# A change to a kernel

A Trainium2 kernel in raw Bass. Each change is traced through the code before it is run; then its result is given, and at the end why.

## The inputs

From the reference program:

~~~python
kernel_name = 'mk_gnn_preln_d2_gnn_r64_c13e15'
~~~

The reference program's inputs, by name, type and shape:

~~~text
x: float32 [100000, 32]
src: int32 [25000]
dst: int32 [25000]
edge_attr_3: float32 [25000, 3]
edge_weight: float32 [25000]
L0_gnn_w1: float32 [1, 64]
L0_gnn_b1: float32 [64]
L0_gnn_w2: float32 [64, 384]
L0_gnn_b2: float32 [384]
L1_gnn_w: float32 [4, 32, 32]
L1_gnn_fc_w: float32 [1, 64]
L1_gnn_fc_b: float32 [1]
L1_gnn_bias: float32 [32]
~~~

## The kernel

This version passes the check below. Parts that the changes do not touch are left out, as marked.

~~~python
from contextlib import ExitStack
from math import sqrt
import numpy as np
import concourse.bass as bass
from concourse import mybir
P = 128
F32 = mybir.dt.float32
I32 = mybir.dt.int32
ALU = mybir.AluOpType
ACT = mybir.ActivationFunctionType
AX = mybir.AxisListType
NODES = 100000
EDGES = 25000
FEAT = 32
MUL = 8
# ... lines 16 to 18 left out
COLS = -(-EDGES // P)
GROUP = 14
HALF = GROUP // 2
CHUNKS = COLS // GROUP
SLOTS = P * COLS
# ... lines 24 to 28 left out
DMA = 16
GATHERED = DMA * GROUP
W16 = 2 * MUL
# ... lines 32 to 75 left out
SORT_PLAN, SORT_STEPS, SORT_END, SORT_TURNS = sort_plan()
def graph_layers(nc, x, src, dst, attr, ew, w1, b1, w2, b2, w, fcw, fcb, bias, eye, posn, flips, out):
    assert CHUNKS * GROUP == COLS and CHUNKS % 2 == 0 and FILLS % 2 == 0 and FILLS < CHUNKS
    with ExitStack() as ctx:
        def sb(name, shape, dt=F32):
            return ctx.enter_context(nc.sbuf_tensor(name, shape, dt))
        def sem(name):
            return ctx.enter_context(nc.semaphore(name))
        nodes1 = nc.dram_tensor("nodes1", [NODES + SLOTS, FEAT], F32).ap()
# ... lines 85 to 88 left out
        ident = sb("ident", [P, P])
        pos = sb("pos", [P, COLS])
        flip = sb("flip", [P, 9])
        eps = sb("eps", [P, 1])
        ones32 = sb("ones32", [P, FEAT])
# ... lines 94 to 113 left out
        src_f = sb("src_f", [P, COLS])
        dst_f = sb("dst_f", [P, COLS])
        dst_ext = sb("dst_ext", [P, COLS + 2])
        idx_src = sb("idx_src", [P, COLS], I32)
# ... lines 118 to 123 stand in the diff
        distT = sb("distT", [P, 2, P])
        stage = sb("stage", [P, 2, 2, GROUP], I32)
        rowring = sb("rowring", [P, 2, GROUP, FEAT])
        def carver(arena):
            at = [0]
            def carve(shape, parts=P):
                n = int(np.prod(shape))
                names = "abcd"[:len(shape)]
                flat = arena[0:parts, at[0]:at[0] + n]
                at[0] += n
# ... lines 134 to 139 stand in the diff
        xc = carve([2, GROUP, FEAT])
        sq = carve([2, GROUP, FEAT])
        h0 = carve([2, GROUP, FEAT])
        z = carve([2, GROUP, W16])
        V = carve([2, GROUP, W16 * 3]).rearrange("p b t (w o) -> p b t w o", o=3)
        f1e = carve([2, GROUP, MUL * 5]).rearrange("p b t (v o) -> p b t v o", o=5)
        crs = carve([3, GROUP, MUL * 3]).rearrange("p b t (v o) -> p b t v o", o=3)
        carve = carver(arena0)
# ... lines 148 to 152 left out
        arena1 = sb("arena1", [P, 4 * GROUP * P])
        carve = carver(arena1)
        hidden = carve([2, GROUP * P], HIDDEN + 1)
        distb = carve([2, GROUP * P], HIDDEN)
        carve = carver(arena1)
        lxc = carve([2 * GROUP, FEAT])
# ... lines 159 to 164 stand in the diff
        vsq = prods[:, 0:3 * COLS].rearrange("p (c o) -> p c o", o=3)
        vn = prods[:, 3 * COLS:6 * COLS].rearrange("p (k c) -> p k c", k=3)
        record = prods[:, 0:RECORD * COLS].rearrange("p (c k) -> p c k", k=RECORD)
        fill = prods[0:FILL_P, 0:2 * FILL_ROWS * FEAT].rearrange("p (b n) -> p b n", b=2)
        mean = sb("mean", [P, 2, 2 * GROUP])
        lsum = sb("lsum", [P, 2, 2 * GROUP])
        vsum = sb("vsum", [P, 2, 2 * GROUP])
# ... lines 172 to 178 stand in the diff
        chain = sb("chain", [FEAT, P + 1])
        pairs = sb("pairs", [P, 2, 2, SORT_COLS])
        skey, spay = pairs[:, :, 0], pairs[:, :, 1]
        gt = sb("gt", [P, P])
        dpay = sb("dpay", [P, P])
        key_ext = sb("key_ext", [P, COLS + 2])
        pay = sb("pay", [P, COLS])
        idx_dst_s = sb("idx_dst_s", [P, COLS], I32)
        idx_out = sb("idx_out", [P, COLS], I32)
        more = sb("more", [P, COLS])
        negopen = sb("negopen", [P, 2, COLS])
        before = sb("before", [1, 1])
        unsorted = sb("unsorted", [P, 1])
        unsorted_1 = sb("unsorted_1", [1, 1])
# ... lines 193 to 199 stand in the diff
        ends = sb("ends", [P, 4, HEADS])
        endT = sb("endT", [HEADS, 2, P])
# ... lines 202 to 204 left out
        psR = ctx.enter_context(nc.psum_tensor("psR", [P, 2, 512], F32))
        psT = ctx.enter_context(nc.psum_tensor("psT", [P, 512], F32))
        psX = ctx.enter_context(nc.psum_tensor("psX", [P, 512], F32))
        prefilled, edges_in, weights_in, copied = map(sem, ("prefilled", "edges_in", "weights_in", "copied"))
        floats, edge_vals = map(sem, ("floats", "edge_vals"))
        before_out, r_record_out, r_record_there = map(sem, ("before_out", "r_record_out", "r_record_there"))
# ... lines 211 to 214 left out
        r_in = [sem("r_in0"), sem("r_in1")]
        prep, acts = sem("prep"), sem("acts")
        vsq_done, vnorm, vstd, idx_src_ready = map(sem, ("vsq_done", "vnorm", "vstd", "idx_src_ready"))
        w2_ready, lweights = sem("w2_ready"), sem("lweights")
        dist_turned, dist_copied, dist_stored = map(sem, ("dist_turned", "dist_copied", "dist_stored"))
        pool_turn, staged = sem("pool_turn"), sem("staged")
        x_in = [sem("x_in0"), sem("x_in1")]
        summed, meaned, centered, squared, varsummed, stded, rstded, normed = map(
            sem, ("summed", "meaned", "centered", "squared", "varsummed", "stded", "rstded", "normed"))
        spread, dotp, dotted, crossed, vectored = map(sem, ("spread", "dotp", "dotted", "crossed", "vectored"))
# ... lines 225 to 232 stand in the diff
            sem, ("sorting", "sort_turned", "sorted_out", "srcorder_in", "idx_ready"))
        l_in = [sem("l_in0"), sem("l_in1")]
        l_summed, l_meaned, l_centered, l_squared, l_varsummed, l_stded, l_rstded, l_normed = map(
            sem, ("l_summed", "l_meaned", "l_centered", "l_squared", "l_varsummed", "l_stded", "l_rstded",
                  "l_normed"))
        l_saved, l_based, l_turned, l_hT, l_logits, l_biased, l_logged = map(
            sem, ("l_saved", "l_based", "l_turned", "l_hT", "l_logits", "l_biased", "l_logged"))
        fill_in = [sem("fill_in0"), sem("fill_in1")]
        fill_added = sem("fill_added")
        fill_out = [sem("fill_out0"), sem("fill_out1")]
        s_turned, s_exp, joining, shifted = map(sem, ("s_turned", "s_exp", "joining", "shifted"))
        weighed, m_turned, m_wT, m_mixed, m_out = map(sem, ("weighed", "m_turned", "m_wT", "m_mixed", "m_out"))
        out_rows = sem("out_rows")
        out_done = [sem("out_done0"), sem("out_done1")]
        TABLE_PART = 800 // (CHUNKS // 2 - 2)
        last_rows = (P - 1) * COLS
        tail = EDGES - last_rows
        def windows(a, start, n):
            return bass.AP(tensor=a.tensor, offset=start, ap=[[COLS, n], [1, COLS + 2]])
        def chunk_cols(n):
            return bass.ds(n * GROUP, GROUP)
        class Steps:
            def __init__(self, eng, s, base=0):
                self.eng, self.s, self.n = eng, s, base
            def do(self, ins):
                ins.then_inc(self.s, 1)
                self.n += 1
            def settle(self):
                self.eng.wait_ge(self.s, self.n)
            def link(self, ins):
                self.do(ins)
                self.settle()
        def bc(ap, axis, n):
            a = ap.unsqueeze(axis)
            shape = list(a.shape)
            shape[axis] = n
            return a.broadcast_to(shape)
        block = ctx.enter_context(nc.Block())
        @block.sync
        def _(sp):
# ... lines 273 to 301 left out
            def sorted_pairs(stored, loaded, ext, payload):
                sp.dma_start(key_pad[1:1 + P * SORT_COLS].rearrange("(p c) -> p c", c=SORT_COLS),
                             skey[:, SORT_END]).then_inc(stored, DMA)
                sp.dma_start(pay_dram.rearrange("(p c) -> p c", c=SORT_COLS), spay[:, SORT_END]
                             ).then_inc(stored, DMA)
                sp.wait_ge(stored, 2 * DMA)
                sp.dma_start(ext, windows(key_pad, 0, P)).then_inc(loaded, DMA)
                sp.dma_start(payload, pay_dram[0:SLOTS].rearrange("(p c) -> p c", c=COLS)).then_inc(loaded, DMA)
                sp.wait_ge(loaded, 2 * DMA)
            sp.wait_ge(flagged, 1)
            with sp.If(sp.value_load(flag[:], min_val=0, max_val=1) > 0):
# ... lines 313 to 317 left out
                sp.sem_inc(r_record_there, 1)
# ... lines 319 to 322 left out
            def dist_load(n, b):
                if not isinstance(n, int) or n >= 2:
                    sp.wait_ge(hid_ready, n - 1)
                sp.dma_start(distb[:, b], dist_row[chunk_cols(n)].rearrange("c p -> (c p)")
# ... lines 327 to 332 stand in the diff
                dist_load(2 * i, 0)
                dist_load(2 * i + 1, 1)
                part = bass.ds((i - 1) * TABLE_PART, TABLE_PART)
                sp.dma_start(table[part], nodes0[part]).then_inc(copied, DMA)
            dist_load(CHUNKS - 2, 0)
# ... lines 338 to 345 stand in the diff
            def fill_load(m, b):
                sp.dma_start(fill[:, b], rows_in[:, bass.ds(m * width, width)]).then_inc(fill_in[b], DMA)
# ... lines 348 to 357 stand in the diff
                for b in range(2):
                    fill_store(2 * i + b, b)
                    sp.wait_ge(fill_out[b], DMA * (i + 1))
                    fill_load(2 * i + 2 + b, b)
            for b in range(2):
                fill_store(FILLS - 2 + b, b)
# ... lines 364 to 369 stand in the diff
            pool.memset(dst_ext_i[:], NODES).then_inc(prefilled, 1)
            pool.memset(dist[:], 0.0).then_inc(prefilled, 1)
# ... lines 372 to 378 left out
            bound = pool.to_reg(NODES - 1)
# ... lines 380 to 386 left out
            with pool.If(pool.value_load(flag[:], min_val=0, max_val=1) > 0):
# ... lines 388 to 406 left out
                for b in range(2):
                    pool.wait_ge(r_in[b], GATHERED * CHUNKS // 2)
            pool.wait_ge(idx_src_ready, 1)
# ... lines 410 to 416 stand in the diff
                    pool.indirect_dma_start(xring[:, b, t], None, x,
                                            bass.IndirectOffsetOnAxis(ap=stage[:, b, 0, t:t + 1], axis=0)
                                            ).then_inc(x_in[b], DMA)
            gather_x(0, 0, 0)
            gather_x(1, 1, 0)
            with pool.Fori(1, CHUNKS // 2) as i:
                gather_x(2 * i, 0, i)
                gather_x(2 * i + 1, 1, i)
            pool.wait_ge(copied, (CHUNKS // 2 - 1) * DMA)
            for b in range(2):
                pool.wait_ge(x_in[b], GATHERED * CHUNKS // 2)
            pool.wait_ge(idx_ready, 1)
            def add_rows(n, b):
                stages(n, CHUNKS, (b, 0, idx_dst))
                pool.wait_ge(rows_ready, n + 1)
                pool.sem_inc(pool_turn, 1)
                for t in range(GROUP):
                    pool.indirect_dma_start(nodes1, bass.IndirectOffsetOnAxis(ap=stage[:, b, 0, t:t + 1], axis=0),
                                            rowring[:, b, t], None, compute_op=ALU.add).then_inc(rows_out[b], DMA)
            def add_rows_again(n, b, rounds):
                pool.wait_ge(rows_out[b], GATHERED * rounds)
                pool.sem_inc(pool_turn, 1)
# ... lines 439 to 441 left out
            with pool.Fori(1, CHUNKS // 2) as i:
                add_rows_again(2 * i, 0, i)
# ... lines 444 to 452 stand in the diff
                    pool.wait_ge(l_centered, n - 1)
                    pool.wait_ge(l_based, n - 1)
                pool.sem_inc(pool_turn, 1)
# ... lines 456 to 470 left out
            def put_rows(n, b):
                stages(n, 4 * CHUNKS, (b, 0, idx_out))
                pool.wait_ge(out_rows, n + 1)
                pool.sem_inc(pool_turn, 1)
                for t in range(GROUP):
                    pool.indirect_dma_start(out, bass.IndirectOffsetOnAxis(ap=stage[:, b, 0, t:t + 1], axis=0),
                                            rowring[:, b, t], None, bounds_check=bound, oob_is_err=False
                                            ).then_inc(out_done[b], DMA)
            def put_rows_again(n, b, rounds):
                pool.wait_ge(out_done[b], GATHERED * rounds)
                pool.sem_inc(pool_turn, 1)
                put_rows(n, b)
            put_rows(0, 0)
            put_rows(1, 1)
# ... lines 485 to 490 stand in the diff
            act.activation(vsq, vec[:], ACT.Square).then_inc(vsq_done, 1)
# ... lines 492 to 494 left out
            act.activation(distT[0:98], psT[0:98, 0:2 * P].rearrange("p (j c) -> p j c", j=2), ACT.Copy
# ... lines 496 to 501 stand in the diff
                if late:
                    act.wait_ge(radial_ready, (n - 1) * GROUP)
                act.activation(hidden[0:HIDDEN, b], distb[:, b], ACT.Relu, bias=b1c[:], scale=w1c[:]
                               ).then_inc(hid_ready, 1)
                act.wait_ge(centered, n + 1)
                act.activation(sq[:, b], xc[:, b], ACT.Square).then_inc(squared, 1)
                act.wait_ge(varsummed, n + 1)
                act.activation(std[:, b, 0:GROUP], vsum[:, b, 0:GROUP], ACT.Sqrt, bias=eps[:], scale=1.0 / FEAT
                               ).then_inc(stded, 1)
                act.wait_ge(normed, n + 1)
                if late:
                    act.wait_ge(prod_done, (n - 1) * GROUP)
                f1 = h0[:, b, :, MUL:].rearrange("p t (v o) -> p t v o", o=3)
                act.activation(f1e[:, b, :, :, 0:3], f1, ACT.Copy)
# ... lines 516 to 537 stand in the diff
                act.wait_ge(l_varsummed, n + 1)
                act.activation(std[:, b], vsum[:, b], ACT.Sqrt, bias=eps[:], scale=1.0 / FEAT).then_inc(l_stded, 1)
                act.wait_ge(l_normed, n + 1)
                act.sem_inc(act_turn, 1)
                act.activation(hd[:, chunk_cols(n)], lh[:, b, GROUP:], ACT.Copy).then_inc(l_saved, 1)
# ... lines 543 to 556 left out
            def mix_chunk(n, b):
                for g in range(4):
                    width = P * min(4, GROUP - 4 * g)
                    act.wait_ge(m_turned, n * 4 + g + 1)
                    if g >= 2 or not isinstance(n, int) or n >= 1:
# ... lines 562 to 570 stand in the diff
                mix_chunk(2 * i, 0)
                mix_chunk(2 * i + 1, 1)
        @block.tensor
        def _(pe):
            pe.wait_ge(weights_in, 15 * DMA)
            pe.wait_ge(compared, 1)
            pe.transpose(psT[0:1, 0:P], unsorted[:], ident[:]).then_inc(flag_turned, 1)
            def sort_turns(steps_done, turned):
                for steps, half in SORT_TURNS:
                    pe.wait_ge(steps_done, steps)
                    for k in range(4):
                        part = (skey if k < 2 else spay)[:, half, (k % 2) * P:(k % 2 + 1) * P]
                        turn = pe.transpose(psX[:, k * P:(k + 1) * P], part, ident[:])
                    turn.then_inc(turned, 1)
            pe.wait_ge(flagged, 1)
            with pe.If(pe.value_load(flag[:], min_val=0, max_val=1) > 0):
                sort_turns(r_sorting, r_sort_turned)
            pe.wait_ge(idx_src_ready, 1)
# ... lines 589 to 594 stand in the diff
            def radial(n, b, h, t):
                k = h * HALF + t
                if k == 0:
                    pe.wait_ge(hid_ready, n + 1)
                if not isinstance(n, int) or n * GROUP + k >= 4:
# ... lines 600 to 616 left out
            def layer0_chunk(n, b):
                for h in range(2):
                    for t in range(HALF):
                        radial(n, b, h, t)
                        if not isinstance(n, int) or 2 * n + h >= 1:
                            reduce(2 * n + h - 1, 1 - h, t)
            layer0_chunk(0, 0)
            layer0_chunk(1, 1)
            with pe.Fori(1, CHUNKS // 2) as i:
                layer0_chunk(2 * i, 0)
                layer0_chunk(2 * i + 1, 1)
# ... lines 628 to 640 stand in the diff
                pe.wait_ge(l_normed, n + 1)
                def turn(g):
                    if g >= 2 or not isinstance(n, int) or n >= 1:
# ... lines 644 to 704 left out
        def _(dve):
            st = Steps(dve, prep)
            TT, TS, STT = dve.tensor_tensor, dve.tensor_scalar, dve.scalar_tensor_tensor
            def late(n, first=2):
                return not isinstance(n, int) or n >= first
# ... lines 710 to 721 left out
            def sort_pairs(so, turned):
                half = turns = 0
                for kind, arg in SORT_PLAN:
                    key, load = skey[:, half], spay[:, half]
# ... lines 726 to 795 left out
            st.link(TS(w2t[:], block_of(3, 3)[:, 2], K_112I, None, ALU.mult))
            STT(m23[:, 0:MUL], block_of(3, 3)[:, 0], K_110, w2t[:], ALU.mult, ALU.add).then_inc(w2_ready, 1)
            dve.wait_ge(vsq_done, 1)
            dve.tensor_reduce(vn[:, 0], vsq, AX.X, ALU.add).then_inc(vnorm, 1)
            dve.wait_ge(vstd, 1)
# ... lines 801 to 833 stand in the diff
                if late(n, 1):
                    dve.wait_ge(reduced, 2 * n + h - 1)
                for t in range(HALF):
                    k = h * HALF + t
                    bank = (b * GROUP + k) % 4
                    dve.wait_ge(radial_ready, n * GROUP + k + 1)
                    TT(prodA[:, h, t], psM[:, bank, 0:NA].rearrange("p (w u) -> p w u", u=W16),
                       bc(z[:, b, k], 2, W16), ALU.mult)
# ... lines 842 to 906 stand in the diff
            st.link(TS(wstk[:], wstk_raw[:], 1.0 / HEADS, None, ALU.mult))
            st.link(dve.tensor_reduce(u_all[:], wmul[:], AX.X, ALU.add))
            for k in range(2):
                for t in range(4):
# ... lines 911 to 935 stand in the diff
            def layer1_chunk(n, b, rounds, filling):
                dve.wait_ge(l_in[b], 2 * GATHERED * rounds)
                dve.tensor_reduce(lsum[:, b], lring[:, b], AX.X, ALU.add).then_inc(l_summed, 1)
                dve.wait_ge(l_summed, n + 1)
                TS(mean[:, b], lsum[:, b], 1.0 / FEAT, None, ALU.mult).then_inc(l_meaned, 1)
                dve.wait_ge(l_meaned, n + 1)
                TT(lxc, lring[:, b], bc(mean[:, b], 2, FEAT), ALU.subtract).then_inc(l_centered, 1)
                TT(xsb[:, chunk_cols(n)], lring[:, b, 0:GROUP], bc(bias_b[:], 1, GROUP), ALU.add).then_inc(l_based, 1)
                if filling:
                    rows = fill[:, b].rearrange("p (r d) -> p r d", d=FEAT)
# ... lines 946 to 971 left out
            def both_ways(step, data, mask_l, mask_r, open_l, open_r, start, op0, op1):
                for h in range(HEADS):
                    dve.tensor_tensor_scan(left[:, :, h], mask_l, data[:, :, h], start, op0, op1)
                for h in range(HEADS):
                    scan = dve.tensor_tensor_scan(right[:, ::-1, h], mask_r[:, ::-1], data[:, ::-1, h],
# ... lines 977 to 1007 left out
            add_join(1, openR[:], ALU.mult, ALU.add)
            st.link(dve.reciprocal(right, left))
            st.link(TT(prob, prob, right, ALU.mult))
            def weigh(n, b):
                if late(n):
# ... lines 1013 to 1035 stand in the diff
    eye = np.eye(P, dtype=np.float32)
    posn = (NODES + np.arange(SLOTS)).reshape(P, COLS).astype(np.float32)
# ... lines 1038 to 1054 left out
~~~

## The check

Each version is built for the chip and then run in the instruction-level simulator with its race detector on. The run must end, and the outputs must be finite and agree with the reference within bounds. A version can fail by a data race, a semaphore race, a deadlock, NaN or inf, wrong values, a read of memory that it has not written, or a refusal by the build. The simulator fills memory that was never written with NaN and refuses most reads of bytes that still belong to an earlier tile.

## Change 1, to the kernel above

~~~diff
--- before.py
+++ after.py
@@ -118,6 +118,7 @@
         idx_dst = sb("idx_dst", [P, COLS], I32)
         idx_tmp = sb("idx_tmp", [P, COLS])
         r5 = sb("r5", [P, COLS, 5])
+        same_d = sb("same_d", [P, COLS])
         same = sb("same", [P, COLS])
         last = sb("last", [P, COLS])
         opened = sb("opened", [P, COLS])
@@ -134,6 +135,11 @@
                 return flat.rearrange(f"p ({' '.join(names)}) -> p {' '.join(names)}",
                                       **dict(zip(names, shape)))
             return carve
+        class Sums:
+            def __init__(self, parts):
+                self.flat = parts
+                self.terms, self.run, self.mask = (
+                    a.rearrange("p b (f t) -> p b f t", f=FEAT) for a in parts)
         arena0 = sb("arena0", [P, 7504])
         carve = carver(arena0)
         xring = carve([2, GROUP, FEAT])
@@ -159,6 +165,9 @@
         lsq = carve([2 * GROUP, FEAT])
         lh = carve([2, 2 * GROUP, FEAT])
         weighted = carve([2, GROUP, P])
+        carve = carver(arena1)
+        sums1 = Sums([carve([2, FEAT * GROUP]) for _ in range(3)])
+        picks = carve([FEAT, GROUP])
         prods = sb("prods", [P, 2 * HALF * (NA + 3 * NB)])
         prodA = prods[:, 0:2 * HALF * NA].rearrange("p (h t w u) -> p h t w u", h=2, t=HALF, w=W16)
         prodB = prods[:, 2 * HALF * NA:].rearrange("p (h t w u) -> p h t w u", h=2, t=HALF, w=W16)
@@ -172,7 +181,9 @@
         std = sb("std", [P, 2, 2 * GROUP])
         rstd = sb("rstd", [P, 2, 2 * GROUP])
         qr = sb("qr", [P, 2, HALF, MUL, 3])
-        msg = sb("msg", [P, COLS, FEAT])
+        hd = sb("hd", [P, COLS, FEAT])
+        carve = carver(hd[:].rearrange("p c f -> p (c f)"))
+        sums0 = Sums([carve([2, FEAT * GROUP]) for _ in range(3)])
         carry = sb("carry", [P, FEAT])
         openrep = sb("openrep", [P, FEAT])
         openT = sb("openT", [FEAT, P])
@@ -193,7 +204,13 @@
         flag = sb("flag", [1, 1], I32)
         record_ring = sb("record_ring", [P, 2, GROUP, RECORD])
         xsb = sb("xsb", [P, COLS, FEAT])
-        hd = msg
+        x_src = xsb
+        lend = sb("lend", [P, FEAT])
+        ends_in = sb("ends_in", [P, COLS])
+        crosses = sb("crosses", [P, 2])
+        idx_carry = sb("idx_carry", [P, 2], I32)
+        picked = sb("picked", [P, FEAT])
+        held = sb("held", [P, FEAT])
         lgt = sb("lgt", [P, GROUP * HEADS])
         negs = sb("negs", [P, 2, COLS])
         openR = sb("openR", [P, COLS])
@@ -225,8 +242,11 @@
         dist_bc = [sem("dist_bc0"), sem("dist_bc1")]
         hid_ready, radial_ready, prod_done, preadded, reduced, q_done, posted = map(
             sem, ("hid_ready", "radial_ready", "prod_done", "preadded", "reduced", "q_done", "posted"))
-        scanned, ends_turned, chained, carried, fixed = map(
-            sem, ("scanned", "ends_turned", "chained", "carried", "fixed"))
+        x_saved = sem("x_saved")
+        masked, joined, summed_up = ([sem(f"{n}{k}") for k in range(2)] for n in ("masked", "joined", "summed_up"))
+        ended, ends_turned, chained, carried = map(sem, ("ended", "ends_turned", "chained", "carried"))
+        carry_out = [sem("carry_out0"), sem("carry_out1")]
+        multiplied, picking, holding = map(sem, ("multiplied", "picking", "holding"))
         act_turn, rows_ready = sem("act_turn"), sem("rows_ready")
         rows_out = [sem("rows_out0"), sem("rows_out1")]
         sorting, sort_turned, sorted_out, srcorder_in, idx_ready = map(
@@ -327,6 +347,8 @@
                              .partition_broadcast(HIDDEN)).then_inc(dist_bc[b], DMA)
             dist_load(0, 0)
             dist_load(1, 1)
+            sp.wait_ge(sorting, SORT_STEPS)
+            sorted_pairs(sorted_out, srcorder_in, key_ext[:], pay[:])
             table = nodes1[0:NODES].rearrange("(a b) d -> a (b d)", a=800)
             nodes0 = x.rearrange("(a b) d -> a (b d)", a=800)
             with sp.Fori(1, CHUNKS // 2 - 1) as i:
@@ -338,8 +360,6 @@
             dist_load(CHUNKS - 1, 1)
             sp.dma_start(nodes1[NODES:NODES + SLOTS].rearrange("(a b) d -> a (b d)", a=784),
                          x[0:SLOTS].rearrange("(a b) d -> a (b d)", a=784)).then_inc(copied, DMA)
-            sp.wait_ge(sorting, SORT_STEPS)
-            sorted_pairs(sorted_out, srcorder_in, key_ext[:], pay[:])
             rows_in = nodes1[0:NODES].rearrange("(p r) d -> p (r d)", p=FILL_P)
             rows_to = out.rearrange("(p r) d -> p (r d)", p=FILL_P)
             width = FILL_ROWS * FEAT
@@ -348,10 +368,7 @@
             def fill_store(m, b):
                 sp.wait_ge(fill_added, m + 1)
                 sp.dma_start(rows_to[:, bass.ds(m * width, width)], fill[:, b]).then_inc(fill_out[b], DMA)
-            for b in range(2):
-                sp.wait_ge(rows_out[b], GATHERED * CHUNKS // 2)
-            sp.wait_ge(posted, 2 * CHUNKS)
-            sp.wait_ge(reduced, 2 * CHUNKS)
+            sp.wait_ge(carry_out[0], DMA)
             fill_load(0, 0)
             fill_load(1, 1)
             with sp.Fori(0, FILLS // 2 - 1) as i:
@@ -364,6 +381,7 @@
             for b in range(2):
                 sp.wait_ge(fill_out[b], DMA * FILLS // 2)
                 sp.wait_ge(out_done[b], GATHERED * CHUNKS // 2)
+            sp.wait_ge(carry_out[1], DMA)
         @block.gpsimd
         def _(pool):
             pool.memset(src_i[:], NODES).then_inc(prefilled, 1)
@@ -410,7 +428,7 @@
             def gather_x(n, b, rounds):
                 if not isinstance(n, int) or n >= 2:
                     pool.wait_ge(x_in[b], GATHERED * rounds)
-                    pool.wait_ge(centered, n - 1)
+                    pool.wait_ge(x_saved, n - 1)
                 pool.sem_inc(pool_turn, 1)
                 stages(n, 0, (b, 0, idx_src))
                 for t in range(GROUP):
@@ -444,9 +462,11 @@
                 add_rows_again(2 * i + 1, 1, i)
             for b in range(2):
                 pool.wait_ge(rows_out[b], GATHERED * CHUNKS // 2)
+            pool.wait_ge(carried, 1)
+            pool.indirect_dma_start(nodes1, bass.IndirectOffsetOnAxis(ap=idx_carry[:, 0:1], axis=0), carry[:],
+                                    None, compute_op=ALU.add).then_inc(carry_out[0], DMA)
+            pool.wait_ge(carry_out[0], DMA)
             pool.wait_ge(idx_ready, 3)
-            pool.wait_ge(posted, 2 * CHUNKS)
-            pool.wait_ge(spread, CHUNKS)
             def gather_l(n, b, rounds):
                 if not isinstance(n, int) or n >= 2:
                     pool.wait_ge(l_in[b], 2 * GATHERED * rounds)
@@ -485,6 +505,9 @@
             with pool.Fori(1, CHUNKS // 2) as i:
                 put_rows_again(2 * i, 0, i)
                 put_rows_again(2 * i + 1, 1, i)
+            pool.wait_ge(holding, CHUNKS + 1)
+            pool.indirect_dma_start(out, bass.IndirectOffsetOnAxis(ap=idx_carry[:, 1:2], axis=0), held[:], None,
+                                    bounds_check=bound, oob_is_err=False).then_inc(carry_out[1], DMA)
         @block.scalar
         def _(act):
             act.wait_ge(idx_src_ready, 1)
@@ -496,6 +519,22 @@
                            ).then_inc(dist_copied, 1)
             act.wait_ge(weights_in, 15 * DMA)
             act.wait_ge(prefilled, 5)
+            def save_x(n, b, rounds):
+                act.wait_ge(x_in[b], GATHERED * rounds)
+                act.sem_inc(act_turn, 1)
+                act.activation(x_src[:, chunk_cols(n)], xring[:, b], ACT.Copy).then_inc(x_saved, 1)
+            def spread_mask(layer, sums, same, n, b):
+                if not isinstance(n, int) or n >= 2:
+                    act.wait_ge(summed_up[layer], n - 1)
+                    act.sem_inc(act_turn, 1)
+                act.activation(sums.mask[:, b, :, 1:], bc(same[:, bass.ds(n * GROUP + 1, GROUP - 1)], 1, FEAT),
+                               ACT.Copy).then_inc(masked[layer], 1)
+            def sum_rows(n, b, rounds):
+                if not isinstance(rounds, int) or rounds > 0:
+                    act.wait_ge(rows_out[b], GATHERED * rounds)
+                act.wait_ge(summed_up[0], n + 1)
+                act.activation(rowring[:, b], sums0.run[:, b].rearrange("p f t -> p t f"), ACT.Copy
+                               ).then_inc(rows_ready, 1)
             def layer0_chunk(n, b, rounds):
                 late = not isinstance(n, int) or n >= 2
                 act.wait_ge(dist_bc[b], DMA * rounds)
@@ -516,22 +555,23 @@
                 act.activation(f1e[:, b, :, :, 3:5], f1[:, :, :, 0:2], ACT.Copy)
                 act.activation(z[:, b, :, 0:MUL], h0[:, b, :, 0:MUL], ACT.Copy)
                 act.activation(V[:, b, :, 0:MUL], f1, ACT.Copy).then_inc(spread, 1)
+                if late:
+                    sum_rows(n - 2, b, rounds - 2)
+                spread_mask(0, sums0, same_d, n, b)
+            for n in range(CHUNKS - 2):
+                save_x(n, n % 2, n // 2 + 1)
+            act.wait_ge(idx_ready, 1)
             layer0_chunk(0, 0, 1)
+            save_x(CHUNKS - 2, 0, CHUNKS // 2)
             layer0_chunk(1, 1, 1)
-            with act.Fori(1, CHUNKS // 2) as i:
+            save_x(CHUNKS - 1, 1, CHUNKS // 2)
+            layer0_chunk(2, 0, 2)
+            layer0_chunk(3, 1, 2)
+            with act.Fori(2, CHUNKS // 2) as i:
                 layer0_chunk(2 * i, 0, i + 1)
                 layer0_chunk(2 * i + 1, 1, i + 1)
-            act.wait_ge(fixed, 1)
-            def rows(n, b, rounds):
-                if not isinstance(n, int) or n >= 2:
-                    act.wait_ge(rows_out[b], GATHERED * rounds)
-                    act.sem_inc(act_turn, 1)
-                act.activation(rowring[:, b], msg[:, chunk_cols(n)], ACT.Copy).then_inc(rows_ready, 1)
-            rows(0, 0, 0)
-            rows(1, 1, 0)
-            with act.Fori(1, CHUNKS // 2) as i:
-                rows(2 * i, 0, i)
-                rows(2 * i + 1, 1, i)
+            sum_rows(CHUNKS - 2, 0, CHUNKS // 2 - 1)
+            sum_rows(CHUNKS - 1, 1, CHUNKS // 2 - 1)
             def layer1_chunk(n, b):
                 act.wait_ge(l_centered, n + 1)
                 act.activation(lsq, lxc, ACT.Square).then_inc(l_squared, 1)
@@ -562,9 +602,12 @@
                         act.wait_ge(m_mixed, n * 4 + g - 1)
                     act.activation(wT[:, g % 2, 0:width], psM[:, g, 0:width], ACT.Copy).then_inc(m_wT, 1)
                 act.wait_ge(m_mixed, n * 4 + 4)
-                act.sem_inc(act_turn, 1)
-                act.activation(msg[:, chunk_cols(n)], psR[:, b, 0:GROUP * FEAT].rearrange("p (t f) -> p t f", f=FEAT),
+                if not isinstance(n, int) or n >= 2:
+                    act.wait_ge(summed_up[1], n - 1)
+                act.activation(sums1.terms[:, b], psR[:, b, 0:GROUP * FEAT].rearrange("p (t f) -> p f t", f=FEAT),
                                ACT.Copy).then_inc(m_out, 1)
+                spread_mask(1, sums1, same, n, b)
+            act.wait_ge(weighed, 1)
             mix_chunk(0, 0)
             mix_chunk(1, 1)
             with act.Fori(1, CHUNKS // 2) as i:
@@ -589,6 +632,7 @@
             for j in range(2):
                 turn = pe.transpose(psT[0:98, j * P:(j + 1) * P], dist[:, 98 * j:98 * j + 98], ident[:])
             turn.then_inc(dist_turned, 1)
+            sort_turns(sorting, sort_turned)
             pe.wait_ge(w2_ready, 1)
             pe.wait_ge(prefilled, 6)
             STEPS24 = [24 * t // HALF for t in range(HALF + 1)]
@@ -628,13 +672,12 @@
             for t in range(HALF):
                 reduce(2 * CHUNKS - 1, 1, t)
             def join_runs(step):
-                pe.wait_ge(scanned, step + 1)
-                pe.transpose(psT[0:FEAT, 0:P], msg[:, COLS - 1, :], ident[:])
+                pe.wait_ge(ended, step + 1)
+                pe.transpose(psT[0:FEAT, 0:P], lend[:], ident[:])
                 pe.transpose(psT[0:FEAT, P:2 * P], openrep[:], ident[:]).then_inc(ends_turned, 1)
                 pe.wait_ge(chained, step + 1)
                 pe.transpose(psT[:, 2 * P:2 * P + FEAT], chain[:, 0:P], ident[0:FEAT, 0:FEAT]).then_inc(ends_turned, 1)
             join_runs(0)
-            sort_turns(sorting, sort_turned)
             pe.wait_ge(lweights, 1)
             def logits_chunk(n, b):
                 starts = (0, 4, 8, GROUP - 4)
@@ -801,33 +844,59 @@
             st.link(dve.reciprocal(vn[:, 2], vn[:, 1]))
             st.do(TT(r5[:, :, 0:2], vec[:, :, 1:3], bc(vn[:, 2], 2, 2), ALU.mult))
             st.link(TT(r5[:, :, 2:5], vec[:], bc(vn[:, 2], 2, 3), ALU.mult))
-            def center(n, b, rounds):
-                dve.wait_ge(x_in[b], GATHERED * rounds)
-                dve.tensor_reduce(lsum[:, b, 0:GROUP], xring[:, b], AX.X, ALU.add).then_inc(summed, 1)
+            def segments(ext, same, last, opened):
+                TT(same, ext[:, 1:COLS + 1], ext[:, 0:COLS], ALU.is_equal)
+                st.link(TT(last, ext[:, 1:COLS + 1], ext[:, 2:], ALU.not_equal))
+                st.link(dve.tensor_tensor_scan(opened, same, same, 1.0, ALU.mult, ALU.mult))
+            segments(dst_ext, same_d[:], last[:], opened[:])
+            TT(idx_tmp[:], dst_f[:], pos[:], ALU.subtract)
+            TT(ends_in[:], opened[:], last[:], ALU.mult)
+            st.link(TS(openrep[:], ones32[:], opened[:, COLS - 1:], None, ALU.mult))
+            st.do(dve.tensor_reduce(crosses[:, 0:1], ends_in[:], AX.X, ALU.max))
+            st.link(TT(idx_tmp[:], idx_tmp[:], last[:], ALU.mult))
+            TT(idx_dst[:], idx_tmp[:], pos[:], ALU.add).then_inc(idx_ready, 1)
+            st.link(TT(picked[:, 0:1], dst_f[:, 0:1], pos[:, 0:1], ALU.subtract))
+            st.do(STT(idx_carry[:, 0:1], picked[:, 0:1], crosses[:, 0:1], pos[:, 0:1], ALU.mult, ALU.add))
+            st.do(dve.memset(sums0.mask[:, :, :, 0:1], 0.0))
+            so = Steps(dve, sorting)
+            so.do(dve.tensor_copy(skey[:, 0, 0:COLS], src_f[:]))
+            so.do(dve.memset(skey[:, 0, COLS:], float(NODES)))
+            so.do(dve.tensor_copy(spay[:, 0, 0:COLS], dst_f[:]))
+            so.do(dve.memset(spay[:, 0, COLS:], float(NODES)))
+            sort_pairs(so, sort_turned)
+            def row_sums(n, b):
+                dve.tensor_reduce(lsum[:, b, 0:GROUP], x_src[:, chunk_cols(n)], AX.X, ALU.add).then_inc(summed, 1)
+            def row_means(n, b):
                 dve.wait_ge(summed, n + 1)
                 TS(mean[:, b, 0:GROUP], lsum[:, b, 0:GROUP], 1.0 / FEAT, None, ALU.mult).then_inc(meaned, 1)
+            def center(n, b):
                 dve.wait_ge(meaned, n + 1)
-                TT(xc[:, b], xring[:, b], bc(mean[:, b, 0:GROUP], 2, FEAT), ALU.subtract).then_inc(centered, 1)
+                TT(xc[:, b], x_src[:, chunk_cols(n)], bc(mean[:, b, 0:GROUP], 2, FEAT), ALU.subtract
+                   ).then_inc(centered, 1)
             def deviate(n, b):
                 dve.wait_ge(squared, n + 1)
                 dve.tensor_reduce(vsum[:, b, 0:GROUP], sq[:, b], AX.X, ALU.add).then_inc(varsummed, 1)
-            def operands(n, b):
+            def invert(n, b):
                 dve.wait_ge(stded, n + 1)
                 dve.reciprocal(rstd[:, b, 0:GROUP], std[:, b, 0:GROUP]).then_inc(rstded, 1)
+            def norm(n, b):
                 dve.wait_ge(rstded, n + 1)
                 STT(h0[:, b], xc[:, b], 0.0, bc(rstd[:, b, 0:GROUP], 2, FEAT), ALU.max, ALU.mult).then_inc(normed, 1)
+            def dot(n, b):
                 dve.wait_ge(normed, n + 1)
                 f1 = h0[:, b, :, MUL:].rearrange("p t (v o) -> p t v o", o=3)
-                r = r5[:, chunk_cols(n)]
-                TT(crs[:, 2], f1, bc(r[:, :, 0:3], 2, MUL), ALU.mult).then_inc(dotp, 1)
+                TT(crs[:, 2], f1, bc(r5[:, chunk_cols(n), 0:3], 2, MUL), ALU.mult).then_inc(dotp, 1)
+            def cross(n, b):
                 dve.wait_ge(spread, n + 1)
-                TT(crs[:, 0], f1e[:, b, :, :, 2:5], bc(r[:, :, 1:4], 2, MUL), ALU.mult)
-                TT(crs[:, 1], f1e[:, b, :, :, 1:4], bc(r[:, :, 2:5], 2, MUL), ALU.mult).then_inc(crossed, 1)
+                TT(crs[:, 0], f1e[:, b, :, :, 2:5], bc(r5[:, chunk_cols(n), 1:4], 2, MUL), ALU.mult)
+                TT(crs[:, 1], f1e[:, b, :, :, 1:4], bc(r5[:, chunk_cols(n), 2:5], 2, MUL), ALU.mult
+                   ).then_inc(crossed, 1)
+            def operands(n, b):
                 dve.wait_ge(dotp, n + 1)
                 dve.tensor_reduce(z[:, b, :, MUL:], crs[:, 2], AX.X, ALU.add).then_inc(dotted, 1)
                 dve.wait_ge(crossed, n + 1)
                 TT(V[:, b, :, MUL:], crs[:, 0], crs[:, 1], ALU.subtract).then_inc(vectored, 1)
-            def products(n, b, h):
+            def products(n, b, h, between=()):
                 if h == 0:
                     dve.wait_ge(dotted, n + 1)
                     dve.wait_ge(vectored, n + 1)
@@ -842,65 +911,77 @@
                     TT(prodB[:, h, t].rearrange("p w (u o) -> p w u o", o=3),
                        bc(psM[:, bank, NA:RADIAL].rearrange("p (w u) -> p w u", u=MUL), 3, 3),
                        bc(V[:, b, k], 2, MUL), ALU.mult).then_inc(prod_done, 1)
+                    if t < len(between) and between[t]:
+                        between[t]()
                 dve.wait_ge(prod_done, n * GROUP + h * HALF + HALF)
                 TT(prodB[:, h, :, 0:MUL], prodB[:, h, :, 0:MUL], prodB[:, h, :, MUL:], ALU.add).then_inc(preadded, 1)
-            def post(n, h):
+            def post(n, b, h):
                 dve.wait_ge(reduced, 2 * n + h + 1)
                 cols = bass.ds(n * GROUP + h * HALF, HALF)
+                terms = sums0.terms[:, b, :, h * HALF:(h + 1) * HALF]
                 a = psR[:, h, 0:HALF * W16].rearrange("p (t u) -> p t u", u=W16)
-                v = psR[:, h, HALF * W16:HALF * (W16 + 3 * MUL)].rearrange("p (t f) -> p t f", f=3 * MUL)
+                v = psR[:, h, HALF * W16:HALF * (W16 + 3 * MUL)].rearrange("p (t f) -> p f t", f=3 * MUL)
                 TT(qr[:, h], bc(a[:, :, MUL:], 3, 3), bc(r5[:, cols, 0:3], 2, MUL), ALU.mult).then_inc(q_done, 1)
-                TS(msg[:, cols, 0:MUL], a[:, :, 0:MUL], 1.0, None, ALU.mult)
+                TS(terms[:, 0:MUL], a[:, :, 0:MUL].rearrange("p t u -> p u t"), 1.0, None, ALU.mult)
                 dve.wait_ge(q_done, 2 * n + h + 1)
-                TT(msg[:, cols, MUL:], qr[:, h].rearrange("p t v o -> p t (v o)"), v, ALU.add).then_inc(posted, 1)
-            def layer0_step(n, b, rounds):
-                center(n, b, rounds)
-                products(n - 1, 1 - b, 0)
+                TT(terms[:, MUL:], qr[:, h].rearrange("p t v o -> p (v o) t"), v, ALU.add).then_inc(posted, 1)
+            def join_chunk(layer, sums, same, n, b):
+                if late(n, 1):
+                    dve.wait_ge(summed_up[layer], n)
+                    STT(sums.terms[:, b, :, 0], sums.run[:, 1 - b, :, GROUP - 1], same[:, bass.ds(n * GROUP, 1)],
+                        sums.terms[:, b, :, 0], ALU.mult, ALU.add).then_inc(joined[layer], 1)
+            def run_sums(layer, sums, n, b):
+                if late(n, 1):
+                    dve.wait_ge(joined[layer], n)
+                dve.wait_ge(masked[layer], n + 1)
+                dve.tensor_tensor_scan(sums.flat[1][:, b], sums.flat[2][:, b], sums.flat[0][:, b], 0.0,
+                                       ALU.mult, ALU.add).then_inc(summed_up[layer], 1)
+            def sum_terms0(n, b):
+                dve.wait_ge(posted, 2 * n + 2)
+                join_chunk(0, sums0, same_d, n, b)
+            def sum_chunk0(n, b):
                 if late(n):
-                    post(n - 2, 1)
-                deviate(n, b)
-                products(n - 1, 1 - b, 1)
-                post(n - 1, 0)
-                operands(n, b)
-            center(0, 0, 1)
-            deviate(0, 0)
-            operands(0, 0)
-            layer0_step(1, 1, 1)
-            with dve.Fori(1, CHUNKS // 2) as i:
-                layer0_step(2 * i, 0, i + 1)
-                layer0_step(2 * i + 1, 1, i + 1)
-            products(CHUNKS - 1, 1, 0)
-            post(CHUNKS - 2, 1)
-            products(CHUNKS - 1, 1, 1)
-            post(CHUNKS - 1, 0)
-            post(CHUNKS - 1, 1)
-            TT(same[:], dst_ext[:, 1:COLS + 1], dst_ext[:, 0:COLS], ALU.is_equal)
-            st.link(TT(last[:], dst_ext[:, 1:COLS + 1], dst_ext[:, 2:], ALU.not_equal))
-            st.do(TT(idx_tmp[:], dst_f[:], pos[:], ALU.subtract))
-            st.link(dve.tensor_tensor_scan(opened[:], same[:], same[:], 1.0, ALU.mult, ALU.mult))
-            st.do(TS(openrep[:], ones32[:], opened[:, COLS - 1:], None, ALU.mult))
-            st.link(TT(idx_tmp[:], idx_tmp[:], last[:], ALU.mult))
-            TT(idx_dst[:], idx_tmp[:], pos[:], ALU.add).then_inc(idx_ready, 1)
-            st.settle()
-            def sum_segments(step):
-                dve.wait_ge(posted, 2 * CHUNKS)
-                if step == 1:
-                    dve.wait_ge(m_out, CHUNKS)
-                for f in range(FEAT):
-                    scan = dve.tensor_tensor_scan(msg[:, :, f], same[:], msg[:, :, f], 0.0, ALU.mult, ALU.add)
-                scan.then_inc(scanned, 1)
-                dve.wait_ge(ends_turned, 2 * step + 1)
+                    dve.wait_ge(rows_ready, n - 1)
+                run_sums(0, sums0, n, b)
+            def layer0_step(n, b, prepare=True, back=True):
+                products(n - 1, 1 - b, 0, (
+                    prepare and (lambda: row_sums(n, b)), prepare and (lambda: row_means(n, b)),
+                    prepare and (lambda: center(n, b)), back and (lambda: post(n - 2, b, 0)),
+                ))
+                products(n - 1, 1 - b, 1, (
+                    prepare and (lambda: deviate(n, b)), back and (lambda: post(n - 2, b, 1)),
+                    prepare and (lambda: invert(n, b)), prepare and (lambda: norm(n, b)),
+                    back and (lambda: sum_terms0(n - 2, b)), prepare and (lambda: dot(n, b)),
+                    back and (lambda: sum_chunk0(n - 2, b)),
+                ))
+                if prepare:
+                    cross(n, b)
+                    operands(n, b)
+            dve.wait_ge(x_saved, CHUNKS - 2)
+            for step in (row_sums, row_means, center, deviate, invert, norm, dot, cross, operands):
+                step(0, 0)
+            layer0_step(1, 1, back=False)
+            dve.wait_ge(x_saved, CHUNKS)
+            layer0_step(2, 0)
+            layer0_step(3, 1)
+            with dve.Fori(2, CHUNKS // 2) as i:
+                layer0_step(2 * i, 0)
+                layer0_step(2 * i + 1, 1)
+            layer0_step(CHUNKS, 0, prepare=False)
+            for h in range(2):
+                post(CHUNKS - 1, 1, h)
+            sum_terms0(CHUNKS - 1, 1)
+            sum_chunk0(CHUNKS - 1, 1)
+            def carry_over(layer, sums):
+                dve.wait_ge(summed_up[layer], CHUNKS)
+                dve.tensor_copy(lend[:], sums.run[:, 1, :, GROUP - 1]).then_inc(ended, 1)
+                dve.wait_ge(ends_turned, 2 * layer + 1)
                 st.link(dve.tensor_copy(openT[:], psT[0:FEAT, P:2 * P]))
                 dve.tensor_tensor_scan(chain[:, 1:], openT[:], psT[0:FEAT, 0:P], 0.0, ALU.mult, ALU.add
                                        ).then_inc(chained, 1)
-                dve.wait_ge(ends_turned, 2 * step + 2)
+                dve.wait_ge(ends_turned, 2 * layer + 2)
                 dve.tensor_copy(carry[:], psT[:, 2 * P:2 * P + FEAT]).then_inc(carried, 1)
-                dve.wait_ge(carried, step + 1)
-                dve.wait_ge(scanned, step + 1)
-                for f in range(FEAT):
-                    fix = STT(msg[:, :, f], opened[:], carry[:, f:f + 1], msg[:, :, f], ALU.mult, ALU.add)
-                fix.then_inc(fixed, 1)
-            sum_segments(0)
+            carry_over(0, sums0)
             for k in range(2):
                 st.do(TT(wmul[:, k], wrep[:], bc(fcw_b[:, k * FEAT:(k + 1) * FEAT], 1, HEADS), ALU.mult))
             st.do(dve.memset(ublk[:], 0.0))
@@ -911,25 +992,23 @@
                     put = dve.tensor_copy(ublk[32 * t:32 * t + 32, k, HEADS * t:HEADS * (t + 1)],
                                           u_all[32 * t:32 * t + 32, k])
             put.then_inc(lweights, 1)
-            so = Steps(dve, sorting)
-            so.do(dve.tensor_copy(skey[:, 0, 0:COLS], src_f[:]))
-            so.do(dve.memset(skey[:, 0, COLS:], float(NODES)))
-            so.do(dve.tensor_copy(spay[:, 0, 0:COLS], dst_f[:]))
-            so.do(dve.memset(spay[:, 0, COLS:], float(NODES)))
-            sort_pairs(so, sort_turned)
             dve.wait_ge(srcorder_in, 2 * DMA)
             key = key_ext[:, 1:COLS + 1]
             dve.tensor_copy(idx_src[:], key).then_inc(idx_ready, 1)
             dve.tensor_copy(idx_dst_s[:], pay[:]).then_inc(idx_ready, 1)
-            TT(same[:], key, key_ext[:, 0:COLS], ALU.is_equal)
-            TT(last[:], key, key_ext[:, 2:], ALU.not_equal)
+            segments(key_ext, same[:], last[:], opened[:])
             st.link(TT(more[:], key, key_ext[:, 2:], ALU.is_equal))
             st.do(TS(negs[:, 0], same[:], 1.0, BIG, ALU.subtract, ALU.mult))
             st.do(TS(negs[:, 1], last[:], -BIG, None, ALU.mult))
-            st.do(dve.tensor_tensor_scan(opened[:], same[:], same[:], 1.0, ALU.mult, ALU.mult))
+            st.link(TT(ends_in[:], opened[:], last[:], ALU.mult))
+            st.do(dve.tensor_reduce(crosses[:, 1:2], ends_in[:], AX.X, ALU.max))
+            st.do(TT(idx_tmp[:], last[:], ends_in[:], ALU.subtract))
             st.do(dve.tensor_tensor_scan(openR[:, ::-1], more[:, ::-1], more[:, ::-1], 1.0, ALU.mult, ALU.mult))
-            st.link(TS(idx_tmp[:], more[:], 2.0 * NODES, None, ALU.mult))
+            st.link(TS(idx_tmp[:], idx_tmp[:], 1.0, -2.0 * NODES, ALU.subtract, ALU.mult))
+            st.do(TS(picked[:, 0:1], crosses[:, 1:2], 1.0, -2.0 * NODES, ALU.subtract, ALU.mult))
             TT(idx_out[:], idx_tmp[:], key, ALU.add).then_inc(idx_ready, 1)
+            st.settle()
+            st.do(TT(idx_carry[:, 1:2], picked[:, 0:1], key[:, 0:1], ALU.add))
             st.do(TS(openrep[:], ones32[:], opened[:, COLS - 1:], None, ALU.mult))
             st.do(TS(negopen[:, 0], opened[:], 1.0, BIG, ALU.subtract, ALU.mult))
             st.link(TS(negopen[:, 1], openR[:], 1.0, BIG, ALU.subtract, ALU.mult))
@@ -1013,23 +1092,45 @@
                     dve.wait_ge(m_turned, 4 * (n - 1))
                 TT(weighted[:, b].rearrange("p t (h f) -> p t h f", h=HEADS), bc(hd[:, chunk_cols(n)], 2, HEADS),
                    bc(prob[:, chunk_cols(n)], 3, FEAT), ALU.mult).then_inc(weighed, 1)
+            def finish(n, b, rounds):
+                dve.wait_ge(m_out, n + 1)
+                join_chunk(1, sums1, same, n, b)
+                run_sums(1, sums1, n, b)
+                if not isinstance(rounds, int) or rounds > 0:
+                    dve.wait_ge(out_done[b], GATHERED * rounds)
+                dve.wait_ge(summed_up[1], n + 1)
+                TT(rowring[:, b], sums1.run[:, b].rearrange("p f t -> p t f"), xsb[:, chunk_cols(n)], ALU.add
+                   ).then_inc(out_rows, 1)
+                dve.wait_ge(out_rows, n + 1)
+                TT(picks, rowring[:, b].rearrange("p t f -> p f t"), bc(ends_in[:, chunk_cols(n)], 1, FEAT), ALU.mult
+                   ).then_inc(multiplied, 1)
+                dve.wait_ge(multiplied, n + 1)
+                dve.tensor_reduce(picked[:], picks, AX.X, ALU.add).then_inc(picking, 1)
+                dve.wait_ge(picking, n + 1)
+                if late(n, 1):
+                    dve.wait_ge(holding, n)
+                    TT(held[:], held[:], picked[:], ALU.add).then_inc(holding, 1)
+                else:
+                    dve.tensor_copy(held[:], picked[:]).then_inc(holding, 1)
             dve.wait_ge(l_saved, CHUNKS)
+            dve.memset(sums1.mask[:, :, :, 0:1], 0.0)
             weigh(0, 0)
             weigh(1, 1)
-            with dve.Fori(1, CHUNKS // 2) as i:
-                weigh(2 * i, 0)
+            finish(0, 0, 0)
+            weigh(2, 0)
+            finish(1, 1, 0)
+            with dve.Fori(1, CHUNKS // 2 - 1) as i:
                 weigh(2 * i + 1, 1)
-            sum_segments(1)
-            dve.wait_ge(fixed, 2)
-            def out_chunk(n, b, rounds):
-                if late(n):
-                    dve.wait_ge(out_done[b], GATHERED * rounds)
-                TT(rowring[:, b], msg[:, chunk_cols(n)], xsb[:, chunk_cols(n)], ALU.add).then_inc(out_rows, 1)
-            out_chunk(0, 0, 0)
-            out_chunk(1, 1, 0)
-            with dve.Fori(1, CHUNKS // 2) as i:
-                out_chunk(2 * i, 0, i)
-                out_chunk(2 * i + 1, 1, i)
+                finish(2 * i, 0, i)
+                weigh(2 * i + 2, 0)
+                finish(2 * i + 1, 1, i)
+            weigh(CHUNKS - 1, 1)
+            finish(CHUNKS - 2, 0, CHUNKS // 2 - 1)
+            finish(CHUNKS - 1, 1, CHUNKS // 2 - 1)
+            carry_over(1, sums1)
+            dve.wait_ge(carried, 2)
+            dve.wait_ge(holding, CHUNKS)
+            TT(held[:], held[:], carry[:], ALU.add).then_inc(holding, 1)
 _INS = ["x", "src", "dst", "edge_attr_3", "edge_weight", "L0_gnn_w1", "L0_gnn_b1", "L0_gnn_w2", "L0_gnn_b2",
         "L1_gnn_w", "L1_gnn_fc_w", "L1_gnn_fc_b", "L1_gnn_bias"]
 def shape_constants():
~~~

### Trace

1. Hunks in order.
- New `same_d`, class `Sums`, `sums1` and `picks` in arena1. `msg` becomes `hd`, with `sums0` carved from it. `x_src = xsb`, plus `lend`, `ends_in`, `crosses`, `idx_carry`, `picked`, `held`.
- Semaphores: `scanned` and `fixed` go; `x_saved`, `masked`, `joined`, `summed_up`, `ended`, `carry_out`, `multiplied`, `picking`, `holding` come.
- SP: `sorted_pairs` moves before the table copy, and fills wait on `carry_out[0]`.
- Pool: gathers wait on `x_saved`; two carry scatters are added.
- ACT: `save_x`, `spread_mask`, `sum_rows`; `mix_chunk` writes `sums1.terms`.
- PE: `sort_turns` moves earlier; `join_runs` reads `lend`.
- DVE: segments and sort come before layer 0, sums run per chunk, layer-1 index arithmetic is rewritten, and `finish` is added.

2. Sizes. COLS = 196, GROUP = 14, CHUNKS = 14. Each part of `Sums` is 2*448 = 896 floats, so three take 2688 of the 6272 floats of `hd`. In arena1 (7168 floats) `sums1` ends at 2688 and `picks` at 3136. `weighted` starts at 896+896+1792 = 3584, so only `lxc`, `lsq` and `lh` are overlaid. The mask memset follows `dve.wait_ge(l_saved, CHUNKS)`, and ACT writes terms only after `weighed` reaches 1. New tensors add about 2 KB per partition; the total cannot be formed from printed lines.

3. Does the x path deadlock? ACT saves chunks 0 to 11. `gather_x(2)` waits `x_saved >= 1`, and `gather_x(13)` waits for 12. DVE starts step 0 at `x_saved >= 12`. ACT runs `layer0_chunk(0)`, saves 12, runs chunk 1, saves 13. DVE step 1 supplies `centered`, `varsummed` and `normed` for chunk 1 before its wait for 14. This closes.

4. Does the moved sort block? SP issues both first dist loads, then waits `sorting`. DVE fills and sorts before layer 0, and PE turns before `w2_ready`. ACT needs only `idx_ready >= 1`, which is incremented before the sort. No cycle appears.

5. Chunk sums, layer 0. In step n, `sum_chunk0(n-2)` waits `masked >= n-1` and, when late, `rows_ready >= n-3`, meaning chunk n-4's rows have left the same half of `run`. ACT's `sum_rows(n-2)` waits `summed_up >= n-1`. For i = 2, chunk 4 calls `sum_rows(2, 0, 1)` and waits 224 on `rows_out[0]`, the first round. The last call is `sum_rows(12, 0, 6)`. `spread_mask(n)` waits `summed_up >= n-1`, so scan n-2 is over. `join_chunk` reads `run[1-b]` after `summed_up >= n`. Counts agree.

6. Delayed `post`. `products(n-1, 1)` waits `reduced >= 2n-2`, while `post(n-2, b, 0)` needs 2n-3 and `post(n-2, b, 1)` needs 2n-2. PE's half 2n-2 uses the psR bank freed by `post(n-2, b, 0)`. PE's own wait lies in omitted lines. No printed cycle follows.

7. Meaning of the carry. `ends_in = opened*last` has at most one 1 per partition. Layer 0 adds carry to `dst[:,0]` where `crosses` is 1, otherwise to a distinct pad row. In layer 1 that row is made out of bounds in `idx_out` and sent once from `held`. The added destinations are distinct, and `carry_out[0]` precedes both fills and layer-1 gathers. The values are intended consistently.

8. Do `sums0` and layer-1 writes to `hd` collide? `lend` is copied, PE waits `ended`, DVE waits `ends_turned`, and only later does `l_normed` let ACT write `hd`. Closed by that chain.

9. First index block on DVE. `st.link(TT(last...))` settles before the scan, and `st.link(scan)` before `ends_in`. `idx_tmp = dst_f - pos` is followed by the linked openrep before `st.link(TT(idx_tmp[:], idx_tmp[:], last[:], ALU.mult))`. `picked` is linked before `idx_carry`. Every read after write has a wait.

10. Second index block. Is the same true? `st.link(TT(ends_in...))` settles. Then:
`st.do(dve.tensor_reduce(crosses[:, 1:2], ...))`
`st.do(TT(idx_tmp[:], last[:], ends_in[:], ALU.subtract))`
`st.do(dve.tensor_tensor_scan(openR[:, ::-1], ...))`
`st.link(TS(idx_tmp[:], idx_tmp[:], 1.0, -2.0 * NODES, ALU.subtract, ALU.mult))`
`do` only increments `prep`, and `link` waits after issuing its instruction. With `st.n` = k after the ends_in link, idx_tmp's writer brings k+2, the scan k+3, the TS k+4. The only waits are for k, before the writer, and k+4, after the reader. So TS reads 196 floats per partition of `idx_tmp` with no wait on their writer.

11. Does the scan between them close it? The Trainium skill's VectorE page says the pipeline drain does not make a same-engine read after write safe and a semaphore is needed; it also reports that one intervening op hid staleness on silicon. That is an observation about timing, and it adds no edge. The kernel treats such a gap as unordered: in `post`, a TS stands between the write of `qr` and its reader, yet `dve.wait_ge(q_done, ...)` is there. `dotp` is also waited on after `cross`. Previously this TS read `more`, which a link had settled, so the exposed pair is new. It executes once, unconditionally.

12. Remaining places. `picked` reads `crosses[:, 1:2]` after the k+4 settle; `idx_out` reads `idx_tmp` after it too. `idx_carry[:, 1:2]` follows `st.settle()`. In `finish`, `out_rows`, `multiplied`, `picking` and `holding` are each waited on. The final `held` add waits `carried >= 2` and `holding >= 14`; Pool waits 15. The dynamic scalar `same[:, ds(n*GROUP, 1)]` is a [P,1] operand, a form the skill allows.

13. Weighing. Deadlock, sizes and carry logic close on printed lines. The unsettled write and read of `idx_tmp` in the layer-1 index block has no ordering on any schedule, and the race detector should meet it before outputs are compared. The forecast is a data race in SBUF on DVE.

Verdict before the run: it fails with a data race (chance of passing: 14 in 100).

### Result

The version deadlocked.

~~~text
DeadlockException: Deadlock detected!
simulate(): machine quiescent with 22 timeline(s) still parked — deadlock:
  Core 0: ACT waits for PL, PL waits for SP, SP waits for ACT.
  The program has branches, so an instruction said to be still to come may never run.
  Core 0: ACT is stuck at I-1589 (EventSemaphore, just before kernel.py:536): rows_out0 (Sem177) is 0 and must be >= 224. PL I-696 (DMACopy, kernel.py:452) would add 16, but comes 6 instructions after I-687, where PL is stuck; 27 more instructions would add to it.
  Core 0: PL is stuck at I-687 (EventSemaphore, just before kernel.py:401): copied (Sem103) is 32 and must be >= 96. SP I-157 (DMACopy, kernel.py:358) adds 16 on each pass of its loop, and SP is stuck in that loop at I-7029; 1 more instruction would add to it.
  Core 0: SP is stuck at I-7029 (FusedRegOps, just before kernel.py:346): hid_ready (Sem152) is 5 and must be >= 6. ACT I-1571 (Activation, kernel.py:543) adds 1 on each pass of its loop, and ACT is stuck in that loop 
~~~

## Trying a fix

ACT is in `layer0_chunk(4)`: `sum_rows(2, 0, 1)` wants `rows_out0` at 224, the adds of chunk 0. Pool issues no add before `copied` reaches 96, six copies. SP has issued two, for 32: its third pass begins with `dist_load(6, 0)`, satisfied by `hid_ready` 5, then `dist_load(7, 1)`, which wants 6. ACT supplies that only in chunk 5. Before the change ACT waited on `rows_out` only after every layer-0 chunk; `sum_rows` inside the loop closes the cycle. The message is cut inside its SP part. A repair must issue all six copies without waiting on ACT. Putting them in their own loop before the paced loads does that and leaves `sum_rows` in place. The unsettled `idx_tmp` pair of step 10, which lies beyond this stop, gets a link too.

~~~diff
--- before.py
+++ after.py
@@ -353,12 +353,13 @@
             nodes0 = x.rearrange("(a b) d -> a (b d)", a=800)
             with sp.Fori(1, CHUNKS // 2 - 1) as i:
+                part = bass.ds((i - 1) * TABLE_PART, TABLE_PART)
+                sp.dma_start(table[part], nodes0[part]).then_inc(copied, DMA)
+            sp.dma_start(nodes1[NODES:NODES + SLOTS].rearrange("(a b) d -> a (b d)", a=784),
+                         x[0:SLOTS].rearrange("(a b) d -> a (b d)", a=784)).then_inc(copied, DMA)
+            with sp.Fori(1, CHUNKS // 2 - 1) as i:
                 dist_load(2 * i, 0)
                 dist_load(2 * i + 1, 1)
-                part = bass.ds((i - 1) * TABLE_PART, TABLE_PART)
-                sp.dma_start(table[part], nodes0[part]).then_inc(copied, DMA)
             dist_load(CHUNKS - 2, 0)
             dist_load(CHUNKS - 1, 1)
-            sp.dma_start(nodes1[NODES:NODES + SLOTS].rearrange("(a b) d -> a (b d)", a=784),
-                         x[0:SLOTS].rearrange("(a b) d -> a (b d)", a=784)).then_inc(copied, DMA)
             rows_in = nodes1[0:NODES].rearrange("(p r) d -> p (r d)", p=FILL_P)
             rows_to = out.rearrange("(p r) d -> p (r d)", p=FILL_P)
@@ -1004,5 +1005,5 @@
             st.do(dve.tensor_reduce(crosses[:, 1:2], ends_in[:], AX.X, ALU.max))
             st.do(TT(idx_tmp[:], last[:], ends_in[:], ALU.subtract))
-            st.do(dve.tensor_tensor_scan(openR[:, ::-1], more[:, ::-1], more[:, ::-1], 1.0, ALU.mult, ALU.mult))
+            st.link(dve.tensor_tensor_scan(openR[:, ::-1], more[:, ::-1], more[:, ::-1], 1.0, ALU.mult, ALU.mult))
             st.link(TS(idx_tmp[:], idx_tmp[:], 1.0, -2.0 * NODES, ALU.subtract, ALU.mult))
             st.do(TS(picked[:, 0:1], crosses[:, 1:2], 1.0, -2.0 * NODES, ALU.subtract, ALU.mult))
~~~

Five table copies of 160 rows and the pad-row copy still bring `copied` to 96, now with no wait on `hid_ready` among them. Pool can then add chunk 0, ACT passes 224, and chunk 5 releases the paced loads. No space is added, and the copies write disjoint rows. Step 10's pair gains its wait. The remaining risk is layer 1, which this run had not reached, and the left-out lines. Chance of passing: 77 in 100.

The patched version passed the check.

The run confirms that the cycle is gone, and no data race was reported; the patched version was not run on a chip. The patch cures the fault. "A repair must issue all six copies without waiting on ACT" is too strong: waits on counts that ACT reaches before it stops are harmless. It gives up the copies' pacing between loads. The copies could also stand before the sort wait. The `openR` link was not tested alone.

## Why change 1 failed

These are real semaphore waits, and the increments that each one lacks lie behind another of them; the rule comes from the code. The Trainium skill's page on debugging hangs lists an unsatisfiable set of waits as a cause, so a chip would hang too (not run). What protected the paced copies before the change was that ACT's layer-0 chunks needed nothing that depended on those copies.

The trace in hindsight. Step 5 stopped short. It recorded "waits 224 on `rows_out[0]`, the first round" and closed with "Counts agree", without asking what the Pool needs before its first row scatter. Step 4 looked at SP only up to the moved sort, so "No cycle appears" covered neither the loop after it nor the Pool's wait on `copied`. Step 13's claim that deadlock closes was therefore false. A slip without effect: step 5 names `sum_rows(12, 0, 6)` as the last call, but `sum_rows(CHUNKS - 1, 1, CHUNKS // 2 - 1)`, that is (13, 1, 6), follows it. Another: step 2 says that only `lxc`, `lsq` and `lh` are overlaid, but `hidden` is carved from the same first 3584 floats of arena1; layer 0 has finished with it before `l_saved` reaches CHUNKS.

Steps 10 and 11 named a second place, the `idx_tmp` pair around the `openR` scan. The patched version settles it by turning that scan's `st.do` into `st.link`. Whether the checker would object to the pair was not run: the deadlock came first, and the patched version no longer has it. On the chip, the observation quoted in step 11, that one intervening op removed such staleness, leaves harm there doubtful.

To carry over. When a wait on another engine's work is added or moved earlier, follow that semaphore back through every wait ahead of its producers, including copies issued inside a loop that the waiting engine itself paces.
